# A change to a kernel

A Trainium2 kernel in raw Bass. Each change is traced through the code before it is run; then its result is given, and at the end why.

## The inputs

From the reference program:

~~~python
kernel_name = 'mk_flamingo_gated_d2_seqx_r8_b98d10'
~~~

The reference program's inputs, by name, type and shape:

~~~text
x: float32 [32, 128, 128]
ctx_1024: float32 [32, 128, 128]
g_xattn: float32 [2]
g_ffn: float32 [2]
L0_xattn_Wq: float32 [128, 128]
L0_xattn_bq: float32 [128]
L0_xattn_Wk: float32 [128, 128]
L0_xattn_bk: float32 [128]
L0_xattn_Wv: float32 [128, 128]
L0_xattn_bv: float32 [128]
L0_xattn_Wo: float32 [128, 128]
L0_xattn_bo: float32 [128]
L0_ffn_ln_scale: float32 [128]
L0_ffn_ln_bias: float32 [128]
L0_ffn_attn_w: float32 [128, 128]
L0_ffn_attn_b: float32 [128]
L0_ffn_gate_w: float32 [8, 128]
L0_ffn_w1: float32 [8, 128, 512]
L0_ffn_b1: float32 [8, 512]
L0_ffn_w2: float32 [8, 512, 128]
L0_ffn_b2: float32 [8, 128]
L0_ffn_next_w: float32 [128, 128]
L0_ffn_next_b: float32 [128]
L1_xattn_Wq: float32 [128, 1024]
L1_xattn_Wk: float32 [128, 1024]
L1_xattn_Wv: float32 [128, 1024]
L1_xattn_Wo: float32 [1024, 128]
L1_xattn_bo: float32 [128]
L1_ffn_router_w: float32 [8, 128]
L1_ffn_gate_w: float32 [8, 352, 128]
L1_ffn_up_w: float32 [8, 352, 128]
L1_ffn_down_w: float32 [8, 128, 352]
~~~

## The kernel

This version passes the check below. Parts that the changes do not touch are left out, as marked.

~~~python
from contextlib import ExitStack
import numpy as np
import concourse.bass as bass
from concourse import mybir
ALU = mybir.AluOpType
ACT = mybir.ActivationFunctionType
F32 = mybir.dt.float32
F16 = mybir.dt.float16
BF16 = mybir.dt.bfloat16
I32 = mybir.dt.int32
AX = mybir.AxisListType
P = 128
B = 32
PAIRS = B // 2
H = 16
D0 = P // H
G = 32
# ... lines 18 to 30 left out
SPLIT = 2 * E * I1 + 2 * H * HD1
# ... lines 32 to 43 left out
def prepare(nc, ctx, normed, raw, A, k):
    def sb(name, shape, dt=F32):
        return ctx.enter_context(nc.sbuf_tensor(name, shape, dt))
# ... lines 47 to 50 left out
    k.ident = sb("ident", [P, P])
    k.gates = sb("gates", [P, 4])
    k.tg = sb("tg", [P, 4])
    k.pick_half = sb("pick_half", [P, H // 2, P], BF16)
    k.stack_sel = sb("stack_sel", [P, 4, H, 4, D0], F16)
    k.w0T_hi = sb("w0T_hi", [P, 3, P], F16)
# ... lines 57 to 63 stand in the diff
    k.ffn_cols = sb("ffn_cols", [P, 4])
    k.b1 = sb("b1", [P, E, H0])
    k.b2 = sb("b2", [P, E])
    k.w1 = sb("w1", [P, E, H0 * P])
    k.w2 = sb("w2", [P, E, H0, P])
    k.M = sb("M", [P, 2, H, P], F16)
# ... lines 70 to 84 left out
    k.bias_landed = ctx.enter_context(nc.semaphore("bias_landed"))
# ... lines 86 to 90 left out
    k.wvT = raw.enter_context(nc.sbuf_tensor("wvT", [P, H // 2, P], F32))
    k.wo1 = raw.enter_context(nc.sbuf_tensor("wo1", [P, H // 2, P], F32))
# ... lines 93 to 102 left out
    with ExitStack() as tmp:
        def tb(name, shape, dt=F32):
            return tmp.enter_context(nc.sbuf_tensor(name, shape, dt))
        def sem(name):
            return tmp.enter_context(nc.semaphore(name))
# ... lines 108 to 115 left out
        with nc.Block() as block:
            @block.sync
            def _(sp):
                for n, name in enumerate(("L0_xattn_Wq", "L0_xattn_Wk", "L0_xattn_Wv", "L0_xattn_Wo",
                                          "L0_ffn_attn_w", "L0_ffn_next_w")):
                    sp.dma_start(small[:, n, :], A[name]).then_inc(small_landed, 16)
                sp.dma_start(router[:, :], A["L1_ffn_router_w"]).then_inc(small_landed, 16)
                load_tokens(sp, A, k, 0, k.x_landed)
                sp.wait_ge(zeroed, 9)
                sp.dma_start(k.expert_rows[E * REGION:, :].rearrange("(j p) w -> p j w", p=P),
                             k.empty_row[:, :].rearrange("p (a w) -> p a w", a=1).broadcast_to([P, LISTED - B, ROW])).then_inc(k.rows_cleared, 16)
            @block.gpsimd
            def _(pool):
# ... lines 129 to 134 left out
                for n, copies in enumerate((slice(0, 4, 2), slice(1, 4, 2), slice(0, 2), slice(2, 4))):
                    part = k.stack_sel[:, n, :, copies, :]
                    nc.gpsimd.affine_select(out=part, in_=part, compare_op=ALU.not_equal, fill=1.0, base=0,
                                            pattern=[[-D0, H], [0, 2], [-1, D0]], channel_multiplier=1)\
# ... lines 139 to 142 left out
                                            fill=1.0, base=-G * r, pattern=[[-1, 4], [0, P]], channel_multiplier=1)\
                        .then_inc(const_ready, 1)
                    pool.wait_ge(const_ready, 7 + r)
            @block.scalar
            def _(act):
                for g, name in enumerate(("g_xattn", "g_ffn")):
# ... lines 149 to 155 stand in the diff
                nc.scalar.activation(k.tg[:, :], k.gates[:, :], ACT.Tanh).then_inc(tg_ready, 1)
                for n, t in ((4, k.attn_wT), (5, k.next_wT)):
                    act.wait_ge(moved_ready, n + 1)
                    nc.scalar.activation(t[:, :], banks[n][:, 0:P], ACT.Copy).then_inc(copied, 1)
                act.wait_ge(moved_ready, 7)
                nc.scalar.activation(k.routerT[:, :], banks[6][:, 0:E], ACT.Copy).then_inc(copied, 1)
# ... lines 162 to 171 left out
            def _(dve):
# ... lines 173 to 197 left out
                nc.vector.tensor_scalar(k.wo0[:, :], banks[3][:, 0:P], k.tg[:, 0:1], None, ALU.mult).then_inc(split_hi, 1)
# ... lines 199 to 203 left out
def on_all(v):
    return v.rearrange("(a n) -> a n", a=1).broadcast_to([P, v.shape[0]])
def column(v):
    return v.rearrange("(p a) -> p a", a=1)
# ... lines 208 to 211 left out
def load_tokens(sp, A, k, n, landed):
    some = slice(n * (B // LOADS), (n + 1) * (B // LOADS))
    sp.dma_start(k.x_sb[:, some, 0:P], A["x"][some].rearrange("b t d -> t b d")).then_inc(landed, 16)
    sp.dma_start(k.ctx_sb[:, some, :], A["ctx_1024"][:, some]).then_inc(landed, 16)
def load_weights(nc, sp, A, k, batches_done):
    ffn0 = 0
    at = 0
    for name, width in (("L1_ffn_gate_w", E * I1), ("L1_ffn_up_w", E * I1), ("L1_xattn_Wq", H * HD1), ("L1_xattn_Wk", H * HD1)):
        sp.dma_start(k.w_raw[:, at:at + width], A[name]).then_inc(k.split_landed, 16)
        at += width
    for t, name in ((k.wvT, "L1_xattn_Wv"), (k.wo1, "L1_xattn_Wo")):
        sp.dma_start(t[:, :, :], A[name].rearrange("(j p) n -> p j n", p=P)).then_inc(k.late_landed, 16)
    for n, name in enumerate(("L0_ffn_ln_scale", "L0_ffn_ln_bias", "L0_ffn_attn_b", "L0_ffn_next_b")):
        sp.dma_start(k.ffn_cols[:, n:n + 1], column(A[name])).then_inc(k.ffn0_landed, 16)
        ffn0 += 16
    sp.wait_ge(batches_done, 6)
    sp.dma_start(k.w1[:, :, :], A["L0_ffn_w1"].rearrange("e d h -> d e h")).then_inc(k.ffn0_landed, 16)
    sp.dma_start(k.w2[:, :, :, :].rearrange("p e c n -> p (e c) n"),
                 A["L0_ffn_w2"].rearrange("e (c p) n -> p (e c) n", p=P)).then_inc(k.ffn0_landed, 16)
    sp.dma_start(k.b1[:, :, :].rearrange("p e c -> p (e c)"), A["L0_ffn_b1"]).then_inc(k.ffn0_landed, 16)
    sp.dma_start(k.b2[:, :], A["L0_ffn_b2"]).then_inc(k.ffn0_landed, 16)
# ... lines 233 to 239 left out
def load_rows(nc, sp, k, i, landed, before=None):
# ... lines 241 to 248 left out
class Norms:
    def __init__(self, nc, ctx, k):
        def sb(name, shape):
            return ctx.enter_context(nc.sbuf_tensor("n_" + name, shape, F32))
        def sem(name):
            return ctx.enter_context(nc.semaphore("n_" + name))
# ... lines 255 to 262 left out
        self.primed, self.bn_done, self.stats_ready, self.var_ready, self.rstd_ready, self.ready = map(
            sem, "primed bn_done stats_ready var_ready rstd_ready ready".split())
    def x(self, n):
        return self.k.x_sb[:, bass.ds(n, 1), 0:P].rearrange("p a n -> p (a n)")
    def prime(self):
        nc = self.nc
        nc.vector.memset(self.half[:, :, :], -0.5).then_inc(self.primed, 1)
        nc.vector.memset(self.carrier[:, 0:2], 0.0).then_inc(self.primed, 1)
    def statistics(self, dve, g, w, wait=True):
# ... lines 272 to 280 left out
        nc.vector.tensor_scalar(self.var[:, w, 0, :], self.stats[:, w, :, 1], EPS, None, ALU.add).then_inc(self.var_ready, 1)
        nc.vector.tensor_scalar(self.var[:, w, 1, :], self.stats[:, w, :, 1], 1.0 + EPS, EPS * EPS, ALU.mult, ALU.add).then_inc(self.var_ready, 1)
    def deviations(self, pool, g, w, wait=True):
# ... lines 284 to 287 left out
    def normalised(self, dve, g, w):
        dve.wait_ge(self.rstd_ready, g + 1)
        for s in range(2):
            for u in range(2):
                self.nc.vector.tensor_scalar(self.xn[:, w, s, u, :], self.x(2 * g + u), self.stats[:, w, u, 0:1], self.rstd[:, w, s, u:u + 1],
                                             ALU.subtract, ALU.mult).then_inc(self.ready, 1)
def normalise(nc, pool, stats, x_b, out, work, s, count):
    nc.gpsimd.tensor_tensor(work[:, 0:1], stats[:, 1:2], work[:, 3:4], ALU.add).then_inc(s, 1)
    nc.gpsimd.tensor_tensor(out, x_b, stats[:, 0:1].broadcast_to([P, P]), ALU.subtract).then_inc(s, 1)
# ... lines 297 to 299 left out
    return nc.gpsimd.tensor_tensor(out, out, work[:, 1:2].broadcast_to([P, P]), ALU.mult)
def first_attention(nc, A, k):
# ... lines 302 to 305 left out
    with ExitStack() as ctx:
        def sb(name, shape, dt=F32):
            return ctx.enter_context(nc.sbuf_tensor("l0_" + name, shape, dt))
        def sem(name):
            return ctx.enter_context(nc.semaphore("l0_" + name))
# ... lines 311 to 316 left out
        bias_row = sb("bias_row", [P, P])
# ... lines 318 to 321 left out
        stack = sb("stack", [P, DEEP, 2, 4, P], F16)
        V = sb("V", [P, 2, H, G])
        neg_max = k.norms.shared[:, 1, 0]
        neg_maxT = sb("neg_maxT", [P, P], BF16)
        probs = (k.downT[:, 0:2].rearrange("p c e n -> p (c e n)").rearrange("p (r n) -> p r n", r=R),
                 k.M[:, :, :, :].rearrange("p a h n -> p (a h n)").bitcast(F32).rearrange("p (r n) -> p r n", r=R))
# ... lines 328 to 341 stand in the diff
        def every_step(engine, step):
            for n in range(FIRST, DEEP * LOOP[0]):
                step(n, n, lambda ahead, n=n: 0 <= n + ahead < B)
            with engine.Fori(*LOOP) as i:
                for s in range(DEEP):
                    step(DEEP * i + s, DEEP * LOOP[0] + s, lambda ahead: True)
# ... lines 348 to 351 left out
        def folded_lo(dve, n):
            dve.wait_ge(k.M_hi_ready, n + 1)
            nc.vector.scalar_tensor_tensor(out=k.M_lo[:, there(n), :], in0=k.fold_bank[n][:, :].rearrange("p (h n) -> p h n", h=4), scalar=k.tg[:, 1:2],
                                           in1=k.M_hi[:, there(n), :], op0=ALU.mult, op1=ALU.subtract).then_inc(k.M_lo_ready, 1)
        k.folded_lo = folded_lo
        with nc.Block() as block:
            @block.sync
            def _(sp):
                for n in range(1, LOADS):
                    load_tokens(sp, A, k, n, tokens_landed)
                k.ffn0_total = load_weights(nc, sp, A, k, x_done)
                for e in range(E):
                    sp.dma_start(k.expert_rows[e * REGION:(e + 1) * REGION, :].rearrange("(j p) w -> p j w", p=P),
                                 k.empty_row[:, :].rearrange("p (a w) -> p a w", a=1).broadcast_to([P, REGION // P, ROW])).then_inc(k.rows_cleared, 16)
            @block.vector
            def _(dve):
                nc.vector.memset(taker[:, :], 0.0).then_inc(primed, 1)
                nc.vector.memset(work[:, :, 2:3], -0.5).then_inc(primed, 1)
                nc.vector.memset(carrier[:, 0:2], 0.0).then_inc(primed, 1)
                nc.vector.memset(work[:, :, 3:4], EPS).then_inc(primed, 1)
                dve.wait_ge(k.x_landed, FIRST_LOADS)
# ... lines 373 to 381 stand in the diff
                        dve.wait_ge(tokens_landed, TOKEN_LOADS)
                    if s >= 2:
                        dve.wait_ge(xn_ready, n - 1)
                    nc.vector.bn_stats(bn[:, s % 2, :], row(k.x_sb, n)).then_inc(bn_done, 1)
                    alone(nc, dve, carrier, bn_done, n + 1)
                    nc.vector.bn_aggr(stats[:, s % 2, :], bn[:, s % 2, :]).then_inc(stats_ready, 1)
                def transposed_lo(n):
                    dve.wait_ge(T_hi_ready, n + 1)
                    nc.vector.tensor_tensor(T_lo[:, :], front_bank[:, 0:P], T_hi[:, :], ALU.subtract).then_inc(T_lo_ready, 1)
                def projected_lo(n, s):
                    dve.wait_ge(qk_hi_ready, 2 * n + 2)
                    for m in range(2):
# ... lines 394 to 405 stand in the diff
                                            AX.X, ALU.max, negate=True).then_inc(max_ready, 1)
                def maxima_out(n):
                    dve.wait_ge(maxT_moved, n + 1)
                    nc.vector.tensor_copy(neg_maxT[:, :], misc_bank[:, 0:P]).then_inc(maxT_ready, 1)
                def divide(n):
                    O = sum_bank[:, :].rearrange("p (h g) -> p h g", g=G)
                    dve.wait_ge(sums_moved, n + 1)
                    nc.vector.reciprocal(inv[:, :], O[:, :, D0]).then_inc(inv_ready, 1)
                    dve.wait_ge(inv_ready, n + 1)
# ... lines 415 to 423 stand in the diff
                    nc.vector.tensor_tensor(row(k.x_sb, n), misc_bank[:, 2 * P:3 * P], row(k.x_sb, n), ALU.add).then_inc(x_done, 1)
                def step(n, s, live):
                    if live(3):
                        transposed_lo(n + 3)
                    if live(-3):
                        add_to_x(n - 3)
                    if live(1):
                        maxima(n + 1, s + 1, 0)
                    if live(0):
                        maxima_out(n)
                    if live(1):
                        maxima(n + 1, s + 1, 1)
                    if live(-2):
# ... lines 437 to 450 stand in the diff
                        if n == FIRST + 1:
                            prime()
                        if n == 0:
                            k.norms.prime()
                        if n in (B - 4, B - 3):
                            dve.wait_ge(k.norms.primed, 2)
# ... lines 457 to 465 left out
            def _(pool):
                pool.wait_ge(primed, 4)
                def step(n, s, live):
# ... lines 469 to 472 left out
                    if s + 5 >= 2:
                        pool.wait_ge(T_moved, b - 1)
                    normalise(nc, pool, stats[:, w, :], row(k.x_sb, b), xn[:, w, 0, :], work[:, w, :], norm_step, 3 * b).then_inc(xn_ready, 1)
                    nc.gpsimd.tensor_copy(row(k.cT_hi, b), row(k.ctx_sb, b)).then_inc(cT_hi_ready, 1)
                    pool.wait_ge(cT_hi_ready, b + 1)
# ... lines 478 to 484 stand in the diff
                    some = bass.ds(c * SPLIT_STEP, SPLIT_STEP)
                    nc.gpsimd.tensor_copy(k.w_hi[:, some], k.w_raw[:, some]).then_inc(w_hi_ready, 1)
                    pool.wait_ge(w_hi_ready, c + 1)
                    nc.gpsimd.tensor_tensor(k.w_lo[:, some], k.w_raw[:, some], k.w_hi[:, some], ALU.subtract)
                for n in range(FIRST, SPLIT_FROM):
# ... lines 490 to 495 left out
                for half in range(2):
                    nc.gpsimd.affine_select(out=k.pick_half[:, :, :], in_=k.pick_half[:, :, :], compare_op=ALU.not_equal,
                                            fill=1.0, base=-HD1 * half, pattern=[[-1, H // 2], [0, P]], channel_multiplier=1)\
                        .then_inc(k.picks_ready, 1)
                    pool.wait_ge(k.picks_ready, half + 1)
                pool.wait_ge(k.norms.primed, 2)
# ... lines 502 to 504 left out
            def _(act):
                act.wait_ge(primed, 4)
                nc.scalar.activation(carrier[:, 2:3], carrier[:, 0:1], ACT.Exp).then_inc(exp_done, R)
                act.wait_ge(k.bias_landed, BIAS_LOADS)
                def transposed_hi(n):
                    act.wait_ge(T_moved, n + 1)
                    nc.scalar.activation(T_hi[:, :], front_bank[:, 0:P], ACT.Copy).then_inc(T_hi_ready, 1)
                def projected_hi(n, s):
                    act.wait_ge(qk_done, n + 1)
                    for m in range(2):
                        nc.scalar.activation(qk_hi[:, s % 2, m, :], front_bank[:, (2 + m) * P:(3 + m) * P], ACT.Identity,
                                             bias=k.bias0[:, m:m + 1]).then_inc(qk_hi_ready, 1)
                def stacked(n, s, m, done, ready):
                    act.wait_ge(done, n + 1)
                    nc.scalar.activation(stack[:, s % DEEP, m].rearrange("p j n -> p (j n)"), stack_bank[:, :], ACT.Copy).then_inc(ready, 1)
# ... lines 520 to 525 stand in the diff
                def step(n, s, live):
                    if live(-1):
                        for r in (2, 3):
# ... lines 529 to 534 stand in the diff
                        for r in (0, 1):
# ... lines 536 to 541 stand in the diff
                        transposed_hi(n + 4)
                every_step(act, step)
                for n in range(4):
                    act.wait_ge(k.folded, n // 2 + 1)
                    nc.scalar.activation(k.M_hi[:, there(n), :], k.fold_bank[n][:, :].rearrange("p (h n) -> p h n", h=4), ACT.Identity, scale=k.tg[:, 1:2])\
                        .then_inc(k.M_hi_ready, 1)
            @block.tensor
            def _(pe):
                def transpose(n, s):
                    pe.wait_ge(xn_ready, n + 1)
                    if s >= 1:
                        pe.wait_ge(qk_lo_ready, 2 * n)
                    if s >= 4:
                        pe.wait_ge(V_ready, n - 3)
                    nc.tensor.transpose(front_bank[:, 0:P], xn[:, s % 2, 0, :], k.ident[:, :]).then_inc(T_moved, 1)
                def project(n, beside):
                    if not beside:
                        pe.wait_ge(T_lo_ready, n + 1)
                    pe.wait_ge(cT_ready, n + 1)
                    for m, (hi, lo) in enumerate(((T_hi[:, :], T_lo[:, :]), (row(k.cT_hi, n), row(k.cT_lo, n)))):
                        last = both_products(nc, front_bank[:, (2 + m) * P:(3 + m) * P],
                                             [(v[:, m, :], t) for v, t in ((k.w0T_hi, hi), (k.w0T_lo, hi), (k.w0T_hi, lo))])
                    last.then_inc(qk_done, 1)
                def project_values(n, s, beside):
                    if beside:
                        pe.wait_ge(T_lo_ready, n + 4)
                    else:
                        pe.wait_ge(qk_lo_ready, 2 * B)
                        pe.wait_ge(V_ready, n)
                    last = both_products(nc, front_bank[:, P:2 * P], [(row(t, n), v[:, 2, :]) for v, t in
                                                                      ((k.w0T_hi, k.cT_hi), (k.w0T_lo, k.cT_hi), (k.w0T_hi, k.cT_lo))])
                    last.then_inc(v_done, 1)
                def stack_up(n, s, m, done):
                    if m == 1:
                        pe.wait_ge(stack_q, n + 1)
                    elif s == 0:
                        pe.wait_ge(qk_lo_ready, 2 * n + 2)
# ... lines 579 to 582 left out
                def score_by_query(n, s, unit):
                    if unit == 0:
                        pe.wait_ge(stack_k, n + 1)
                    if s >= 1 or unit:
                        pe.wait_ge(max_ready, R * n + 2 * unit)
# ... lines 588 to 592 left out
                    last.then_inc(scored, 1)
                def transpose_maxima(n, s, beside):
                    if not beside:
                        pe.wait_ge(max_ready, R * n + R)
                    if s >= 3:
                        pe.wait_ge(x_done, n - 2)
                    nc.tensor.transpose(misc_bank[:, 0:P], neg_max[:, s % 2, :], k.ident[:, :]).then_inc(maxT_moved, 1)
                def score_by_key(n, s, unit):
                    if unit == 0:
                        pe.wait_ge(maxT_ready, n + 1)
                    pe.wait_ge(exp_done, R * n + R + 2 * unit)
                    for j in range(4):
                        for r in (2 * unit, 2 * unit + 1):
                            rows = slice(G * r, G * r + G)
                            nc.tensor.matmul(b_bank[r % 2][:, j * P:j * P + P], k.pick_strip[rows, j, :], neg_maxT[rows, :],
                                             start=j == 0, stop=False, tile_position=(G * r, 0), skip_group_check=True)
                    for j in range(4):
                        for r in (2 * unit, 2 * unit + 1):
                            rows = slice(G * r, G * r + G)
                            last = nc.tensor.matmul(b_bank[r % 2][:, j * P:j * P + P], stack[rows, s % DEEP, 1, j, :], stack[rows, s % DEEP, 0, j, :],
                                                    start=False, stop=j == 3, tile_position=(G * r, 0), skip_group_check=True)
                    last.then_inc(shifted, 1)
                def weigh(n, s, beside):
                    if not beside:
                        pe.wait_ge(exp_done, R * n + 2 * R)
                        pe.wait_ge(V_ready, n + 1)
                    for j in range(4):
                        for r in range(R):
                            last = nc.tensor.matmul(sum_bank[G * r:G * r + G, j * P:j * P + P], V[:, s % 2, 4 * j + r, :],
# ... lines 622 to 628 left out
                def transpose_heads(n, s, beside):
                    pe.wait_ge(heads_ready, n + 1)
                    if not beside and s >= 1:
                        pe.wait_ge(x_done, n)
                    nc.tensor.transpose(misc_bank[:, P:2 * P], heads_out[:, :], k.ident[:, :]).then_inc(heads_moved, 1)
                def project_heads(n):
                    pe.wait_ge(headsT_ready, n + 1)
                    nc.tensor.matmul(misc_bank[:, 2 * P:3 * P], headsT[:, :], k.wo0[:, :], start=True, stop=True).then_inc(projected, 1)
# ... lines 637 to 643 left out
                def step(n, s, live):
# ... lines 645 to 659 left out
                    if live(2):
                        stack_up(n + 2, s + 2, 0, q_stacked)
# ... lines 662 to 667 left out
                    if live(2):
                        stack_up(n + 2, s + 2, 1, k_stacked)
                    if live(-2):
                        transpose_heads(n - 2, s - 2, live(0))
                    if live(-1):
                        weigh(n - 1, s - 1, live(0))
                    if live(4):
                        transpose(n + 4, s + 4)
                    if live(-2):
                        project_heads(n - 2)
# ... lines 678 to 683 stand in the diff
        def sb(name, shape, dt=F32):
            return ctx.enter_context(nc.sbuf_tensor("f0_" + name, shape, dt))
        def sem(name):
            return ctx.enter_context(nc.semaphore("f0_" + name))
        unit = sb("unit", [P, 3])
# ... lines 689 to 695 left out
        names = ("primed T_moved T_ready attn_done xa_ready "
                 "hid_done hid_ready eo_done eo_ready next_done outT_ready back_done x_done").split()
        (primed, T_moved, T_ready, attn_done, xa_ready,
         hid_done, hid_ready, eo_done, eo_ready, next_done, outT_ready, back_done, x_done) = map(sem, names)
        with nc.Block() as block:
            @block.sync
            def _(sp):
                for c, (c0, rows) in enumerate(CHUNKS):
                    sp.dma_start(k.downT[0:rows, c, :, :].rearrange("p e n -> p (e n)"), A["L1_ffn_down_w"][c0:c0 + rows, :]).then_inc(k.down_landed, 16)
            @block.vector
            def _(dve):
                nc.vector.memset(unit[:, 0:1], 0.0).then_inc(primed, 1)
                nc.vector.memset(unit[:, 2:3], 0.0).then_inc(x_done, 2)
                dve.wait_ge(k.ffn0_landed, k.ffn0_total)
                def transposed(g, w):
                    dve.wait_ge(T_moved, g + 1)
                    nc.vector.tensor_copy(znT[:, w, 0, :], t_bank[:, 0:2 * P]).then_inc(T_ready, 1)
                    nc.vector.tensor_scalar(znT[:, w, 1, :], t_bank[:, 2 * P:4 * P], k.ffn_cols[:, 0:1], k.ffn_cols[:, 1:2],
                                            ALU.mult, ALU.add).then_inc(T_ready, 1)
                def attended(g, w):
                    dve.wait_ge(T_ready, 2 * g + 1)
                    dve.wait_ge(attn_done, g + 1)
                    nc.vector.scalar_tensor_tensor(out=xaT[:, :], in0=attn_bank[:, 0:2 * P], scalar=k.ffn_cols[:, 2:3],
                                                   in1=znT[:, w, 0, :], op0=ALU.add, op1=ALU.add).then_inc(xa_ready, 1)
                def add_to_x(g):
                    dve.wait_ge(back_done, g + 1)
                    for u in range(2):
                        nc.vector.scalar_tensor_tensor(out=norms.x(2 * g + u), in0=attn_bank[:, (2 + u) * P:(3 + u) * P], scalar=k.tg[:, 2:3],
                                                       in1=norms.x(2 * g + u), op0=ALU.mult, op1=ALU.add).then_inc(x_done, 1)
# ... lines 725 to 744 left out
            def _(act):
                act.wait_ge(primed, 1)
# ... lines 747 to 804 left out
def second_attention(nc, k):
    Q = 4
    with ExitStack() as ctx:
        def sb(name, shape, dt=F32):
            return ctx.enter_context(nc.sbuf_tensor("l1_" + name, shape, dt))
        def sem(name):
            return ctx.enter_context(nc.semaphore("l1_" + name))
# ... lines 812 to 817 left out
        bias_row = sb("bias_row", [P, P])
        T_hi = sb("T_hi", [P, P], F16)
        T_lo = sb("T_lo", [P, P], F16)
        qk_hi = sb("qk_hi", [P, 2, 2, H // 2, P], F16)
        qk_lo = sb("qk_lo", [P, 2, 2, H // 2, P], F16)
        qk = k.w1[:, 0:4, :].rearrange("p (u m) n -> p u m n", u=2)
        Z = sb("Z", [P, 2, H, P + 1])
        neg_max = sb("neg_max", [P, P])
        neg_maxT = sb("neg_maxT", [P, P], BF16)
        probs = sb("probs", [P, H, P])
        inv = sb("inv", [P, H])
# ... lines 829 to 842 left out
        before = sb("before", [P, P], BF16)
# ... lines 844 to 864 left out
        a_bank, b_bank, pv_bank = (
            [ctx.enter_context(nc.psum_tensor(f"l1_{name}{n}", [P, 512], F32)) for n in range(2)]
            for name in ("a", "b", "pv"))
        names = ("primed bn_done stats_ready norm_step xn_ready bias_added T_moved T_hi_ready T_lo_ready qk_done qk_ready qk_hi_ready qk_lo_ready "
                 "z_done Z_ready scored max_ready maxT_moved maxT_ready shifted exp_done pv_done inv_ready "
                 "summed x_done consts ones_ready rowsT_moved rowsT_ready routed chosen chose ranked placing slots_ready scattered "
                 "tiling ends_ready first_Z_ready row_primed row_summed row_stats_ready row_var_ready row_rstd_ready row_ready").split()
        (primed, bn_done, stats_ready, norm_step, xn_ready, bias_added, T_moved, T_hi_ready, T_lo_ready, qk_done, qk_ready, qk_hi_ready, qk_lo_ready,
         z_done, Z_ready, scored, max_ready, maxT_moved, maxT_ready, shifted, exp_done, pv_done, inv_ready,
# ... lines 874 to 877 left out
        first_T = [b_bank[0][:, n * P:n * P + P] for n in range(2)]
        first_qk = (qk_bank, b_bank[1], qk_bank, b_bank[1])
# ... lines 880 to 883 left out
        with nc.Block() as block:
# ... lines 885 to 892 left out
            def _(dve):
# ... lines 894 to 897 left out
                nc.vector.memset(carrier[:, 0:2], 0.0).then_inc(primed, 1)
                nc.vector.memset(work[:, :, 2:3], -0.5).then_inc(primed, 1)
                nc.vector.memset(work[:, :, 3:4], EPS).then_inc(primed, 1)
                dve.wait_ge(primed, 3)
                statistics(0, 0)
                statistics(1, 1)
                nc.vector.memset(neg_max[:, :], 0.0).then_inc(primed, 1)
                nc.vector.memset(Z[:, :, :, P:P + 1], 1.0).then_inc(primed, 1)
                nc.vector.tensor_scalar(bias_row[:, :], k.bo[:, 1, :], k.tg[:, 1:2], None, ALU.mult).then_inc(primed, 1)
                nc.vector.memset(taker[:, :], 0.0).then_inc(summed, 4)
                dve.wait_ge(summed, 4)
                nc.vector.memset(qk[:, 0, 0, 0:1], 0.0).then_inc(qk_lo_ready, 4)
# ... lines 910 to 914 left out
                def maxima(n, u, halves=range(2)):
                    dve.wait_ge(scored, 2 * n + u + 1)
                    for half in halves:
                        at = HD1 * half + Q * u
                        nc.vector.tensor_reduce(neg_max[:, at:at + Q], a_bank[half][:, :].rearrange("p (t n) -> p t n", t=Q),
                                                AX.X, ALU.max, negate=True).then_inc(max_ready, 1)
                def maxima_out(n):
                    dve.wait_ge(maxT_moved, n + 1)
                    nc.vector.tensor_copy(neg_maxT[:, :], a_bank[0][:, 0:P]).then_inc(maxT_ready, 1)
                def sums(n, w, m):
# ... lines 925 to 930 left out
                    for h, total in enumerate((row(k.x_sb, n), acc[:, w, 0:P])):
                        j = 2 * m + h
                        if m == 0 and h == 1:
                            dve.wait_ge(x_done, n + 1)
                            nc.vector.tensor_scalar(total, O[:, h, 0:P], inv[:, j:j + 1], None, ALU.mult).then_inc(summed, 1)
# ... lines 936 to 938 left out
                        nc.vector.scalar_tensor_tensor(out=total, in0=O[:, h, 0:P], scalar=inv[:, j:j + 1], in1=total,
                                                       op0=ALU.mult, op1=ALU.add).then_inc(summed, 1)
# ... lines 941 to 952 left out
                def rows_variances(j):
                    dve.wait_ge(row_stats_ready, 2 * j + 2)
                    nc.vector.tensor_scalar(row_var[:, :], row_stats[:, :, 1], EPS, None, ALU.add).then_inc(row_var_ready, 1)
                    nc.vector.tensor_scalar(row_mean[:, :], row_stats[:, :, 0], -1.0, None, ALU.mult).then_inc(row_var_ready, 1)
# ... lines 957 to 961 left out
                def each(t):
                    return t.rearrange("p (v a) -> p v a", a=1).broadcast_to([P, 2, E])
                def both(t):
                    return t.rearrange("p (a e) -> p a e", a=1).broadcast_to([P, 2, E])
                def choose(j, part):
# ... lines 967 to 971 left out
                    elif part == 2:
                        nc.vector.tensor_tensor(equal[:, :, :], equal[:, :, :], both(less8[:, :]), ALU.mult).then_inc(chosen, 1)
# ... lines 974 to 985 left out
                def put(j, part):
                    dve.wait_ge(placing, 5 * j + part + 1)
                    if part == 0:
                        nc.vector.tensor_tensor(place[:, :, :], ranks[:, 0:2, :], both(ends[:, :]), ALU.add).then_inc(placing, 1)
                    elif part == 1:
                        nc.vector.tensor_tensor(place[:, :, :], place[:, :, :], onehot[:, :, :], ALU.mult).then_inc(placing, 1)
                    elif part == 2:
                        nc.vector.tensor_reduce(slot[:, :], place[:, :, :], AX.X, ALU.add).then_inc(placing, 1)
                    else:
                        nc.vector.tensor_copy(slot_i[:, :], slot[:, :]).then_inc(slots_ready, 1)
                        nc.vector.tensor_tensor(ends[:, :], ends[:, :], ranks[:, 2, :], ALU.add).then_inc(placing, 1)
# ... lines 997 to 1001 left out
                dve.wait_ge(primed, 6)
# ... lines 1003 to 1107 left out
                then(nc.vector.scalar_tensor_tensor(out=tiles_i[:, :], in0=ends[0:1, :], scalar=float(P - 1), in1=region[0:1, :],
                                                    op0=ALU.add, op1=ALU.subtract))
                then(nc.vector.tensor_scalar(tiles_i[:, :], tiles_i[:, :], 7, None, ALU.arith_shift_right))
                then(nc.vector.tensor_copy(tiles[:, :], tiles_i[:, :]))
                nc.vector.tensor_scalar(skip[:, :], tiles[:, :], float(-P), float(REGION), ALU.mult, ALU.add).then_inc(ends_ready, 1)
                then(nc.vector.tensor_copy(upto[:, 0, 4:4 + E], tiles[:, :]))
                for n in range(3):
                    old, new, d = upto[:, n % 2], upto[:, 1 - n % 2], 2 ** n
                    then(nc.vector.tensor_tensor(new[:, 4:4 + E], old[:, 4:4 + E], old[:, 4 - d:4 - d + E], ALU.add))
                over_tiles = lambda t: t.rearrange("p (a e) -> p a e", a=1).broadcast_to([1, LISTED, E])
                dve.wait_ge(ends_ready, 2)
                then(nc.vector.tensor_tensor(passed[:, :, :], over_tiles(upto[:, 1, 4:4 + E]), tile_no[:, :, :], ALU.is_le))
                nc.vector.tensor_tensor(skipped[:, :, :], passed[:, :, :], over_tiles(skip[:, :]), ALU.mult).then_inc(ends_ready, 1)
                then(nc.vector.tensor_reduce(owner[:, :], passed[:, :, :], AX.X, ALU.add))
                dve.wait_ge(ends_ready, 3)
                nc.vector.tensor_reduce(offset[:, :], skipped[:, :, :], AX.X, ALU.add).then_inc(ends_ready, 1)
                then(nc.vector.scalar_tensor_tensor(out=digits[:, :, :], in0=owner[:, :].rearrange("p (s n) -> p s n", n=TILES_STEP), scalar=float(E - 1),
                                                    in1=digit[:, :].rearrange("p (a n) -> p a n", a=1).broadcast_to([1, LISTED // TILES_STEP, TILES_STEP]),
                                                    op0=ALU.min, op1=ALU.mult))
                dve.wait_ge(ends_ready, 4)
                nc.vector.scalar_tensor_tensor(out=k.tile_row[:, :], in0=tile_no[:, :, 0], scalar=float(P), in1=offset[:, :],
                                               op0=ALU.mult, op1=ALU.add).then_inc(ends_ready, 1)
                then(nc.vector.tensor_reduce(code[:, :], digits[:, :, :], AX.X, ALU.add))
                then(nc.vector.scalar_tensor_tensor(out=k.tile_expert[:, :], in0=code[:, 1:TILES // TILES_STEP + 1], scalar=float(E ** TILES_STEP),
                                                    in1=code[:, 0:TILES // TILES_STEP], op0=ALU.mult, op1=ALU.add))
                dve.wait_ge(ends_ready, 5)
            @block.gpsimd
            def _(pool):
                pool.wait_ge(primed, 3)
# ... lines 1137 to 1139 left out
                def take(column, semaphore, value):
                    pool.wait_ge(semaphore, value)
                    nc.gpsimd.tensor_tensor(taker[:, column:column + 1], taker[:, 0:1], taker[:, 0:1], ALU.add)
                def bias(n, column):
                    take(column, xn_ready, n + 1)
                    nc.gpsimd.tensor_tensor(row(k.x_sb, n), row(k.x_sb, n), bias_row[:, :], ALU.add).then_inc(bias_added, 1)
                def deviations(j):
# ... lines 1147 to 1149 left out
                    nc.gpsimd.tensor_tensor(rows[:, :, SHIFT], row_mean[:, :], rows[:, :, DEVIATION], ALU.mult).then_inc(row_ready, 1)
# ... lines 1151 to 1156 left out
                def rows_out(n, u, j=None):
# ... lines 1158 to 1160 left out
                    nc.gpsimd.tensor_tensor(rows[:, u, :].rearrange("p (a n) -> p a n", a=1), k.x_sb[:, bass.ds(n, 1), :],
                                            acc[:, u, :].rearrange("p (a n) -> p a n", a=1), ALU.add).then_inc(x_done, 1)
                def rests(n, w, first=False):
                    for u in range(2):
                        for m in range(2):
                            pool.wait_ge(qk_hi_ready, 3 + u if first else 4 * n + 2 * u + m + 1)
                            nc.gpsimd.tensor_tensor(qk_lo[:, w, m, Q * u:Q * u + Q].rearrange("p t n -> p (t n)"), qk[:, u, m, :],
                                                    qk_hi[:, w, m, Q * u:Q * u + Q].rearrange("p t n -> p (t n)"), ALU.subtract).then_inc(qk_lo_ready, 1)
# ... lines 1169 to 1188 left out
                pool.wait_ge(primed, 6)
# ... lines 1190 to 1202 left out
            def _(act):
                act.wait_ge(primed, 1)
                nc.scalar.activation(carrier[:, 2:3], carrier[:, 0:1], ACT.Exp).then_inc(exp_done, 4)
                def transposed_hi(n, source=tz_bank[:, 0:P]):
                    act.wait_ge(T_moved, n + 1)
                    nc.scalar.activation(T_hi[:, :], source, ACT.Copy).then_inc(T_hi_ready, 1)
                def projected(n, m, u):
                    act.wait_ge(qk_done, 4 * n + 2 * u + m + 1)
                    act.wait_ge(qk_lo_ready, 4 * n + 2 * u + m + 1)
                    nc.scalar.activation(qk[:, u, m, :], qk_bank[:, :], ACT.Copy).then_inc(qk_ready, 1)
                def projected_hi(n, w, m, u):
                    act.wait_ge(qk_ready, 4 * n + 2 * u + m + 1)
                    nc.scalar.activation(qk_hi[:, w, m, Q * u:Q * u + Q].rearrange("p t n -> p (t n)"), qk[:, u, m, :], ACT.Copy)\
                        .then_inc(qk_hi_ready, 1)
                def exponentials(n, u, half):
                    act.wait_ge(shifted, 2 * n + u + 1)
                    at = 2 * Q * u + Q * half
                    nc.scalar.activation(probs[:, at:at + Q, :].rearrange("p h n -> p (h n)"), b_bank[half][:, :], ACT.Exp,
                                         scale=float(HD1) ** -0.5).then_inc(exp_done, 1)
                def z_out(n, w, q):
                    act.wait_ge(z_done, Q * n + q + 1)
                    nc.scalar.activation(Z[:, w, Q * q:Q * q + Q, 0:P], tz_bank[:, :].rearrange("p (h n) -> p h n", h=Q), ACT.Copy)\
                        .then_inc(Z_ready, 1)
                for at, (m, u) in enumerate(FIRST_ORDER):
                    act.wait_ge(qk_done, at + 1)
                    if at == 0:
                        act.wait_ge(qk_lo_ready, 4)
                    nc.scalar.activation(qk[:, u, m, :], first_qk[at][:, :], ACT.Copy).then_inc(qk_ready, 1)
                    act.wait_ge(qk_ready, at + 1)
                    nc.scalar.activation(qk_hi[:, 0, m, Q * u:Q * u + Q].rearrange("p t n -> p (t n)"), qk[:, u, m, :], ACT.Copy).then_inc(qk_hi_ready, 1)
# ... lines 1233 to 1238 left out
                nc.scalar.activation(carrier[:, 2:3], carrier[:, 0:1], ACT.Copy).then_inc(Z_ready, Q)
# ... lines 1240 to 1266 left out
            def _(pe):
# ... lines 1268 to 1273 left out
                def project(n, m, u, first=None, bank=qk_bank):
# ... lines 1275 to 1287 left out
                    last.then_inc(qk_done, 1)
# ... lines 1289 to 1302 left out
                def score_by_query(n, w, u, wait=True):
                    pe.wait_ge(qk_hi_ready, 4 * n + 2 * u + 2 if wait else 3 + u)
                    if u:
                        pe.wait_ge(max_ready, 4 * n + 2)
                    elif wait:
                        pe.wait_ge(maxT_ready, n)
# ... lines 1309 to 1313 left out
                    last.then_inc(scored, 1)
                def transpose_maxima(n):
                    pe.wait_ge(max_ready, 4 * n + 4)
                    nc.tensor.transpose(a_bank[0][:, 0:P], neg_max[:, :], k.ident[:, :]).then_inc(maxT_moved, 1)
                def score_by_key(n, w, u):
                    if u == 0:
                        pe.wait_ge(maxT_ready, n + 1)
                    pe.wait_ge(exp_done, 4 * n + 2 * u + 4)
                    pe.wait_ge(qk_lo_ready, 4 * n + 2 * u + 6)
                    for t in range(Q):
                        for half, some in enumerate(HALVES):
                            nc.tensor.matmul(b_bank[half][:, t * P:t * P + P], k.pick_half[some, Q * u + t, :], neg_maxT[some, :],
                                             start=t == 0, stop=False, tile_position=(HD1 * half, 0), skip_group_check=True)
                    for key, query in ((qk_hi, qk_hi), (qk_lo, qk_hi), (qk_hi, qk_lo)):
                        for t in range(Q):
                            for half, some in enumerate(HALVES):
                                last = nc.tensor.matmul(b_bank[half][:, t * P:t * P + P], key[some, w, 1, Q * u + t, :], query[some, w, 0, Q * u + t, :],
                                                        start=False, stop=query is qk_lo and t == Q - 1, tile_position=(HD1 * half, 0), skip_group_check=True)
                    last.then_inc(shifted, 1)
# ... lines 1333 to 1367 left out
                project(0, 1, 1, first=0, bank=b_bank[1])
# ... lines 1369 to 1433 left out
def second_ffn(nc, k, out):
    U = TILES_STEP
    STEPS = TILES // U
    rows = k.x_sb
    with ExitStack() as ctx:
        def sb(name, shape, dt=F32):
            return ctx.enter_context(nc.sbuf_tensor("f1_" + name, shape, dt))
        def sem(name):
            return ctx.enter_context(nc.semaphore("f1_" + name))
# ... lines 1443 to 1468 left out
        with nc.Block() as block:
# ... lines 1470 to 1476 left out
            def _(dve):
# ... lines 1478 to 1485 left out
                def hidden(i, v, w):
                    dve.wait_ge(up_done, U * i + v + 1)
                    dve.wait_ge(silu_ready, U * i + v + 1)
                    nc.vector.tensor_tensor(hid[:, w, :], up_bank[w][:, 0:I1], silu[:, w, :], ALU.mult).then_inc(hid_ready, 1)
                def results(i, v, half_i, p):
# ... lines 1491 to 1495 left out
                    nc.vector.scalar_tensor_tensor(out=result[:, p, v, :], in0=out_bank[:, 0:P], scalar=k.tg[:, 3:4],
                                                   in1=row(U * i + v), op0=ALU.mult, op1=ALU.add).then_inc(result_ready, 1)
# ... lines 1498 to 1512 left out
            def _(pool):
                nc.gpsimd.memset(taker[:, :], 0.0).then_inc(taker_ready, 1)
                last_row = pool.to_reg(B * P - 1)
                def scatter(i, p):
                    last = isinstance(i, int) and i == STEPS - 1
                    pool.wait_ge(token_ready, i + 1)
                    for v in range(U):
                        if v == 0 or last:
                            pool.wait_ge(result_ready, U * i + (v + 1 if last else U))
                        if v == 0:
                            pool.wait_ge(taker_ready, i + 1)
                            nc.gpsimd.tensor_tensor(taker[:, 1:2], taker[:, 0:1], taker[:, 0:1], ALU.add).then_inc(taker_ready, 1)
# ... lines 1525 to 1533 left out
            def _(act):
# ... lines 1535 to 1543 left out
                def transposed_hi(i, p):
                    act.wait_ge(T_moved, U * i + U)
                    nc.scalar.activation(T_hi[:, p, :], t_bank[:, 0:U * P], ACT.Copy).then_inc(T_hi_ready, U)
                def first_hi(v):
                    act.wait_ge(T_moved, v + 1)
                    nc.scalar.activation(T_hi[:, 0, tile(v)], first_bank[v][:, 0:P], ACT.Copy).then_inc(T_hi_ready, 1)
# ... lines 1550 to 1552 left out
                def hidden_transposed(n, w):
                    act.wait_ge(hidT_moved, n + 1)
                    nc.scalar.activation(hidT[:, w, :], hT_bank[w][:, 0:WIDE], ACT.Copy).then_inc(hidT_ready, 1)
# ... lines 1556 to 1579 left out
            def _(pe):
                def experts(i):
                    packed = pe.value_load(k.tile_expert[0:1, bass.ds(i, 1)], min_val=0, max_val=E ** (2 * U) - 1)
                    values = [pe.snap((packed >> (3 * n)) & (E - 1)) for n in range(2 * U)]
# ... lines 1584 to 1657 left out
def kernel(**inputs):
# ... lines 1659 to 1661 left out
    arrays, A = {}, {}
# ... lines 1663 to 1669 left out
    for name in _NAMES:
# ... lines 1671 to 1673 left out
        A[name] = nc.dram_tensor("in_" + name, a.shape, mybir.dt.from_np(a.dtype), kind="ExternalInput").ap()
# ... lines 1675 to 1678 left out
~~~

## The check

Each version is built for the chip and then run in the instruction-level simulator with its race detector on. The run must end, and the outputs must be finite and agree with the reference within bounds. A version can fail by a data race, a semaphore race, a deadlock, NaN or inf, wrong values, a read of memory that it has not written, or a refusal by the build. The simulator fills memory that was never written with NaN and refuses most reads of bytes that still belong to an earlier tile.

## Change 1, to the kernel above

~~~diff
--- before.py
+++ after.py
@@ -57,7 +57,7 @@
     k.w0T_lo = sb("w0T_lo", [P, 3, P], F16)
     k.wo0 = sb("wo0", [P, P])
     k.bias0 = sb("bias0", [P, 3])
-    k.bv0 = sb("bv0", [P, P])
+    k.bv0 = sb("bv0", [P, 1])
     k.bo = sb("bo", [P, 2, P])
     k.attn_wT = sb("attn_wT", [P, P])
     k.next_wT = sb("next_wT", [P, P])
@@ -149,7 +149,7 @@
                     act.dma_start(k.gates[:, 2 * g:2 * g + 2], on_all(A[name])).then_inc(g_landed, 16)
                 for n, name in enumerate(("L0_xattn_bq", "L0_xattn_bk")):
                     act.dma_start(k.bias0[:, n:n + 1], column(A[name])).then_inc(k.bias_landed, 16)
-                act.dma_start(k.bv0[:, :], on_all(A["L0_xattn_bv"])).then_inc(k.bias_landed, 16)
+                act.dma_start(k.bv0[:, :], column(A["L0_xattn_bv"])).then_inc(k.bias_landed, 16)
                 for n, name in enumerate(("L0_xattn_bo", "L1_xattn_bo")):
                     act.dma_start(k.bo[:, n, :], on_all(A[name])).then_inc(k.bias_landed, 16)
                 act.wait_ge(g_landed, 32)
@@ -328,14 +328,15 @@
         sums = k.downT[:, 2].rearrange("p e n -> p (e n)")[:, 0:4 * P]
         inv = sb("inv", [P, H])
         heads_out, headsT = (k.norms.shared[:, 0, w, 1, :] for w in range(2))
+        bv_wide = heads_out
         *a_bank, stack_bank, front_bank = k.fold_bank
         b_bank = [ctx.enter_context(nc.psum_tensor(f"l0_b{n}", [P, 512], F32)) for n in range(2)]
         misc_bank, sum_bank = (ctx.enter_context(nc.psum_tensor(f"l0_{name}", [P, 512], F32)) for name in ("misc", "sum_bank"))
         names = ("primed bn_done stats_ready norm_step xn_ready cT_hi_ready cT_ready bias_added T_moved T_hi_ready T_lo_ready qk_done qk_hi_ready "
-                 "qk_lo_ready v_done V_ready q_stacked k_stacked stack_q stack_k scored max_ready maxT_moved maxT_ready shifted "
+                 "qk_lo_ready v_done V_ready bv_ready bv_projected q_stacked k_stacked stack_q stack_k scored max_ready maxT_moved maxT_ready shifted "
                  "exp_done pv_done sums_ready sums_moved inv_ready heads_ready heads_moved headsT_ready projected x_done tokens_landed w_hi_ready").split()
         (primed, bn_done, stats_ready, norm_step, xn_ready, cT_hi_ready, cT_ready, bias_added, T_moved, T_hi_ready, T_lo_ready, qk_done, qk_hi_ready,
-         qk_lo_ready, v_done, V_ready, q_stacked, k_stacked, stack_q, stack_k, scored, max_ready, maxT_moved, maxT_ready, shifted,
+         qk_lo_ready, v_done, V_ready, bv_ready, bv_projected, q_stacked, k_stacked, stack_q, stack_k, scored, max_ready, maxT_moved, maxT_ready, shifted,
          exp_done, pv_done, sums_ready, sums_moved, inv_ready, heads_ready, heads_moved, headsT_ready, projected, x_done, tokens_landed, w_hi_ready) = map(sem, names)
         def row(t, n):
             return t[:, bass.ds(n, 1), 0:P].rearrange("p a n -> p (a n)")
@@ -373,9 +374,12 @@
                 dve.wait_ge(primed, 4)
                 def prime():
                     dve.wait_ge(k.bias_landed, BIAS_LOADS)
-                    nc.vector.tensor_scalar(bias_row[:, :], k.bo[:, 0, :], k.tg[:, 0:1], None, ALU.mult).then_inc(primed, 1)
+                    nc.vector.tensor_copy(bv_wide[:, :], k.bv0[:, :].broadcast_to([P, P])).then_inc(bv_ready, 1)
                     nc.vector.memset(neg_max[:, :, :], 0.0).then_inc(primed, 1)
                     nc.vector.memset(V[:, :, :, :], 1.0).then_inc(primed, 1)
+                    dve.wait_ge(bv_projected, 1)
+                    nc.vector.scalar_tensor_tensor(out=bias_row[:, :], in0=k.bo[:, 0, :], scalar=k.tg[:, 0:1], in1=b_bank[0][:, 0:P],
+                                                   op0=ALU.mult, op1=ALU.add).then_inc(primed, 1)
                     dve.wait_ge(primed, 7)
                 def statistics(n, s):
                     if s == B // LOADS:
@@ -394,12 +398,6 @@
                         nc.vector.scalar_tensor_tensor(out=qk_lo[:, s % 2, m, :], in0=front_bank[:, (2 + m) * P:(3 + m) * P],
                                                        scalar=k.bias0[:, m:m + 1], in1=qk_hi[:, s % 2, m, :],
                                                        op0=ALU.add, op1=ALU.subtract).then_inc(qk_lo_ready, 1)
-                def values(n, s, beside):
-                    dve.wait_ge(v_done, n + 1)
-                    if beside:
-                        dve.wait_ge(qk_hi_ready, 2 * n + 8)
-                    nc.vector.tensor_tensor(V[:, s % 2, :, 0:D0], front_bank[:, P:2 * P].rearrange("p (h d) -> p h d", h=H),
-                                            k.bv0[:, :].rearrange("p (h d) -> p h d", h=H), ALU.add).then_inc(V_ready, 1)
                 def maxima(n, s, r):
                     dve.wait_ge(scored, 2 * n + r // 2 + 1)
                     nc.vector.tensor_reduce(neg_max[:, s % 2, G * r:G * r + 4], a_bank[r % 2][:, :].rearrange("p (j n) -> p j n", j=4),
@@ -415,9 +413,6 @@
                     nc.vector.tensor_tensor(heads_out[:, :].rearrange("p (h d) -> p h d", h=H), O[:, :, 0:D0],
                                             inv[:, :].rearrange("p (h a) -> p h a", a=1).broadcast_to([P, H, D0]), ALU.mult)\
                         .then_inc(heads_ready, 1)
-                def heads_transposed(n):
-                    dve.wait_ge(heads_moved, n + 1)
-                    nc.vector.tensor_copy(headsT[:, :], misc_bank[:, P:2 * P]).then_inc(headsT_ready, 1)
                 def add_to_x(n):
                     dve.wait_ge(projected, n + 1)
                     dve.wait_ge(bias_added, n + 1)
@@ -437,14 +432,10 @@
                         divide(n - 2)
                     if live(1):
                         maxima(n + 1, s + 1, 2)
-                    if live(0):
-                        values(n, s, live(3))
                     if live(3):
                         projected_lo(n + 3, s + 3)
                     if live(1):
                         maxima(n + 1, s + 1, 3)
-                    if live(-2):
-                        heads_transposed(n - 2)
                     if live(5):
                         statistics(n + 5, s + 5)
                     if isinstance(n, int):
@@ -478,7 +469,7 @@
                     nc.gpsimd.tensor_tensor(row(k.cT_lo, b), row(k.ctx_sb, b), row(k.cT_hi, b), ALU.subtract).then_inc(cT_ready, 1)
                     pool.wait_ge(xn_ready, b + 1)
                     if isinstance(b, int) and b == 0:
-                        pool.wait_ge(primed, 5)
+                        pool.wait_ge(primed, 7)
                     nc.gpsimd.tensor_tensor(taker[:, 1:2], taker[:, 0:1], taker[:, 0:1], ALU.add)
                     nc.gpsimd.tensor_tensor(row(k.x_sb, b), row(k.x_sb, b), bias_row[:, :], ALU.add).then_inc(bias_added, 1)
                 def split(c):
@@ -520,6 +511,16 @@
                 def exponentials(n, s, r):
                     act.wait_ge(shifted, 2 * n + r // 2 + 1)
                     nc.scalar.activation(probs[s % 2][:, r, :], b_bank[r % 2][:, :], ACT.Exp, scale=float(D0) ** -0.5).then_inc(exp_done, 1)
+                def values(n, s, beside):
+                    act.wait_ge(v_done, n + 1)
+                    if beside:
+                        act.wait_ge(qk_done, n + 4)
+                    if s == 0:
+                        act.wait_ge(primed, 7)
+                    nc.scalar.activation(V[:, s % 2, :, 0:D0], front_bank[:, P:2 * P].rearrange("p (h d) -> p h d", h=H), ACT.Copy).then_inc(V_ready, 1)
+                def heads_transposed(n):
+                    act.wait_ge(heads_moved, n + 1)
+                    nc.scalar.activation(headsT[:, :], misc_bank[:, P:2 * P], ACT.Copy).then_inc(headsT_ready, 1)
                 def sums_out(n):
                     act.wait_ge(pv_done, n + 1)
                     nc.scalar.activation(sums[:, :], sum_bank[:, :], ACT.Copy).then_inc(sums_ready, 1)
@@ -529,6 +530,8 @@
                             exponentials(n - 1, s - 1, r)
                     if live(2):
                         stacked(n + 2, s + 2, 0, q_stacked, stack_q)
+                    if live(0):
+                        values(n, s, live(3))
                     if live(3):
                         projected_hi(n + 3, s + 3)
                     if live(0):
@@ -536,6 +539,8 @@
                             exponentials(n, s, r)
                     if live(2):
                         stacked(n + 2, s + 2, 1, k_stacked, stack_k)
+                    if live(-2):
+                        heads_transposed(n - 2)
                     if live(-1):
                         sums_out(n - 1)
                     if live(4):
@@ -678,6 +683,8 @@
                 for n in range(WARM_UP):
                     nc.tensor.matmul(sum_bank[:, :], k.pick_strip[:, 0, :], k.pick_strip[:, :, :].rearrange("p j n -> p (j n)"),
                                      start=True, stop=True)
+                pe.wait_ge(bv_ready, 1)
+                nc.tensor.matmul(b_bank[0][:, 0:P], bv_wide[:, :], k.wo0[:, :], start=True, stop=True).then_inc(bv_projected, 1)
                 every_step(pe, step)
 def first_ffn(nc, A, k, norms):
     with ExitStack() as ctx:
~~~

### Trace

1. The hunks in order.
 - `k.bv0` shrinks from [P, P] to [P, 1].
 - Its DMA becomes `column(A["L0_xattn_bv"])`, still +16 on `bias_landed`.
 - `bv_wide = heads_out`; new semaphores `bv_ready`, `bv_projected`.
 - `prime()`: a broadcast copy into `bv_wide`, two memsets, a wait on `bv_projected`, then `bias_row` from `k.bo`, `k.tg` and `b_bank[0]`.
 - `values` and `heads_transposed` leave the vector engine; their calls go too.
 - Pool's wait for batch 0 becomes `primed` 7.
 - Scalar gains `values`, `heads_transposed` and two calls.
 - Tensor gains one matmul before `every_step`.

2. Algebra. The old V held v + bv. Each head is the probability-weighted sum divided by the sum of probabilities, so the bias adds exactly bv to the head output. Projection by `k.wo0` adds bv @ wo0 to every row. `k.wo0` is written as `tensor_scalar(k.wo0, banks[3], k.tg[:, 0:1], None, ALU.mult)`, so it already holds the gate. The matmul has lhsT = `bv_wide` with bv_wide[d, m] = bv[d], giving out[m, n] = sum over d of bv[d]·wo0[d, n], gated once. `bias_row` = bo·tg + that. The gate is applied once to each part, so the values agree.

3. Is the column order of bv consistent with wo0's rows? `heads_out` has columns h·D0 + d; `headsT` has those on partitions, and wo0 contracts over them. `column` puts element p on partition p. The old code viewed bv0 columns as (h d), the same order.

4. Names and lists. The names string has `V_ready bv_ready bv_projected q_stacked`, and the tuple has the same order. Two more semaphores: the total cannot be formed from the printed lines. Growth of two is small.

5. `primed` count. Four memsets give 4. `prime()` adds memset, memset and bias_row: 7. `dve.wait_ge(primed, 7)` stays. Waits at intermediate values: scalar and pool wait for 4, which only the first four can meet. Pool's old `primed` 5 meant bias_row came first; now bias_row is last, and pool waits for 7, which needs all three. No wait for 5 remains on a printed line.

6. Deadlock at start. `prime()` runs in the step with `n == FIRST + 1`. Tensor waits for `bv_ready` before `every_step`, so every transpose comes after it. FIRST is left out; `live(5)` for statistics suggests FIRST = -5. At n = -5 the vector engine runs statistics(0). live(3) is false at -5, since -5+3 = -2. At n = -4, `statistics(1)` then prime: no tensor-produced value is needed before. `transposed_lo(n+3)` first runs at n = -3. So bv_ready fires without waiting on tensor. `k.bias_landed` depends on DMA only. Tensor then runs the matmul and vector resumes. Does the vector engine hold anything tensor needs between? Tensor's wait is only `bv_ready`. No cycle.

7. Is statistics(1) dependent on pool? `xn_ready` waits apply at s >= 2. Pool at batch 0 waits `primed` 7 after its `xn_ready` for b = 0. Statistics(2) at n = -3 waits xn_ready >= 1, already given before pool's block. Closed.

8. bv_wide memory: `k.norms.shared[:, 0, 0, 1, :]`. `neg_max = k.norms.shared[:, 1, 0]` uses index 1 on the first axis, disjoint from index 0. The neg_max memset therefore does not touch it. The first write of heads_out is divide(0) at n = 2, which follows `sums_moved`, long after the tensor matmul. Vector already waited for `bv_projected`. `xn` is indexed separately. Its declaration is left out, but the heads_out name was already a separate region in this phase. headsT uses w = 1. The lines of Norms' own use are unchanged, examined in step 12.

9. b_bank[0] reuse. The matmul writes b_bank[0][:, 0:P]; vector reads after `bv_projected` 1. The next tensor write of b_bank[0] is `score_by_key(0, .., 0)`, which waits `exp_done` >= R (the priming activation) and `maxT_ready` >= 1. maxT_ready comes from `maxima_out(0)`, later in vector's order than the bias_row read, and prime ends with a wait for `primed` 7, so the read is complete. start=True at j == 0 resets the bits. Who owned the bank before? Tensor's prior block work is behind a Block end. Bank closed. The operand rule holds too: one PSUM input in the scalar_tensor_tensor, fp32 matmul on fp32 operands.

10. Reads of matmul operands: `bv_wide` complete by `bv_ready` 1; `k.wo0` written in the earlier block. `tensor_copy` with a broadcast of a [P,1] source is an access pattern of step 0; legal. `k.tg` is read likewise after an earlier block.

11. values on scalar. For n = 0: waits `v_done` 1; beside is live(3), so `qk_done` >= 4; s == 0 waits primed 7. Here s for n = 0 must be 0 in the loop numbering; n and s are equal in the unrolled part. V's memset to 1.0 is thus ordered before the scalar's write. The front_bank hazard: PSUM bank shared with tensor. The old wait `qk_hi_ready` >= 2n+8 meant projected_hi(n+3) had finished, which implied tensor's project(n+3) done, and it kept vector and scalar off one another. Now scalar reads values before projected_hi(n+3), so `qk_done` >= n+4 proves that project(n+3) finished writing front_bank. Does tensor write front_bank while scalar reads V? Next is transpose(n+4), with `V_ready` >= n+1 when s+4 >= 4. Closed. Vector reads of front_bank: transposed_lo(n+3) completes before project(n+3), by `T_lo_ready`. projected_lo(n+3) waits `qk_hi_ready` 2(n+3)+2, after both projected_hi, which come after values on scalar's in-order queue. Closed.

12. Is project_values before project(n+3) or after? Its beside wait is `T_lo_ready` n+4; either way scalar waits both. With beside false (n = 29, 30, 31): tensor waits `qk_lo_ready` 2B and `V_ready` n; scalar waits v_done. No vector reader remains. V buffer reuse: writing V[s%2] for n needs weigh(n-2) complete. Before, vector's divide(n-2) preceded values(n) in step n and waited `sums_moved` n-1. Now scalar's sums_out(n-2), in step n-1, waits `pv_done` n-1 and precedes values(n). Closed. The reader of V, weigh(n), waits V_ready n+1 when not beside; when beside it waits elsewhere, seemingly nothing: exp_done and V_ready are skipped. In step n+1 beside, score_by_key(n+1) unit 0 waits exp_done R(n+1)+R = 4n+8, exponentials(n, r=3) being scalar step n+1. Values(n) in step n precedes it on scalar, strict FIFO completion, and transpose(n+4) in step n already waited V_ready. Closed.

13. heads_transposed on scalar at n-2: waits `heads_moved` n-1. misc_bank: could scalar's read meet another engine? Vector's maxima_out(n) reads misc_bank[:, 0:P] when `maxT_moved` n+1; tensor writes misc in transpose_maxima(n), then in transpose_heads(n-2). Formerly both readers were vector, in order. In step n tensor issues transpose_heads(n-2) after score_by_key(n), whose unit 0 waits `maxT_ready` n+1. So maxima_out(n) finished before heads_moved. transpose_maxima(n+1) on tensor waits `max_ready` R(n+2) when not beside. When beside, the `max_ready` wait is the one in `score_by_query(n+2)` unit 0, whose call is in left-out lines; previously maxima(n+1, 3) preceded heads_transposed in vector order, so no printed wait of max_ready protected it either. project_heads(n-2) waits `headsT_ready`, issued at step n end, before tensor's step n+1, so the transpose and maxima_out(n+1) follow. add_to_x(n-2) at n+1 waits projected. Closed.

14. headsT reuse: heads_transposed(n-2) overwrites headsT while project_heads(n-3) reads. x_done is not waited on by scalar, but heads_moved n-1 follows project_heads(n-3) in tensor order, in-order completion. The race detector sees the semaphore from the later tensor instruction. heads_out overwrite: divide(n-2) needs transpose_heads(n-3) done. Vector formerly waited heads_moved in heads_transposed(n-3); now add_to_x(n-3), before divide(n-2) in the same step, waits `projected` n-2, after it on tensor. Closed.

15. Deadlock in the loop: scalar places heads_transposed(n-2) after exponentials(n, 0..1) and stacked k, before sums_out(n-1). Tensor: score_by_key(n), stack k, transpose_heads(n-2), weigh(n-1), transpose(n+4) waiting V_ready n+1, set early in scalar's step, project_heads. Heads_ready needs divide(n-2), whose sums_moved come from sums_out(n-2), step n-1. values(n) needs v_done and qk_done n+4 in tensor's step n; those sit in left-out lines before stack. score_by_key(n) unit 0 needs exp_done 4n+4 from exponentials(n-1, 3), scalar's first item. If project_values stood after score_by_key unit 1, which needs exp_done 4n+6 from exponentials after values, it would lock; projected_hi(n+3) already stood before those, but project_values' position is left out. stack_bank and the printed order do not settle it.

16. The riskiest new accesses are the scalar read of V's bank and that unseen order; `pe.wait_ge(V_ready, n - 3)` and `act.wait_ge(qk_done, n + 4)` close the first. Nothing printed fails. The forecast is a pass.

Verdict before the run: it passes the check (chance of passing: 80 in 100).

### Result

The version passed the check. It also gave the right result on a Trainium2 chip.

## Why change 1 passed

A near version failed with a data race:

~~~text
PsumBankConflict: PSUM bank conflict (core 0): Activation READ(fold_bank3) and the earlier PE WRITE(fold_bank3) both use PSUM bank 3, partitions 0-31, and nothing orders them: the earlier instruction is PE instruction #112 and engine Activation is only synchronized with PE instructions through #106.
Prior Instruction I-1662 :  PE Matmult out=[dt.float32@fold_bank3_set+384:[[512, 128], [1, 128]]] in=[dt.float16@cT_set+4736:[[8704, 128], [1, 128]], dt.float16@w0T_hi_set+128:[[384, 128], [1, 128]]] start_tensor_calc=False stop_tensor_calc=True tile_size=(128, 128) tile_position=(0, 0)  update:S[l0_qk_done]++1
[cut]
~~~

From that version to this one:

~~~diff
--- before.py
+++ after.py
@@ -512,6 +512,8 @@
                     act.wait_ge(shifted, 2 * n + r // 2 + 1)
                     nc.scalar.activation(probs[s % 2][:, r, :], b_bank[r % 2][:, :], ACT.Exp, scale=float(D0) ** -0.5).then_inc(exp_done, 1)
-                def values(n, s):
+                def values(n, s, beside):
                     act.wait_ge(v_done, n + 1)
+                    if beside:
+                        act.wait_ge(qk_done, n + 4)
                     if s == 0:
                         act.wait_ge(primed, 7)
@@ -530,5 +532,5 @@
                         stacked(n + 2, s + 2, 0, q_stacked, stack_q)
                     if live(0):
-                        values(n, s)
+                        values(n, s, live(3))
                     if live(3):
                         projected_hi(n + 3, s + 3)
~~~

The riskiest place is `values`, moved to the scalar engine. It reads `front_bank[:, P:2 * P]`, while `project(n + 3)` writes columns 256 to 511 of the same bank. `act.wait_ge(v_done, n + 1)` covers only `project_values`. `act.wait_ge(qk_done, n + 4)` also covers `project(n + 3)`, the (n+4)th increment of `qk_done`. The next tensor write, `transpose(n + 4)`, waits for `V_ready` n+1.

The near version lacks the `qk_done` wait. Its message names `fold_bank3`, which is `front_bank` by the unpacking of `k.fold_bank`. Offset 384 is `(2 + m) * P` at m = 1, and the write updates `l0_qk_done`. Activation was synchronized only through PE #106. #112 is six later, which fits six products of `project` after the last product of `stack_up` for `q_stacked`. The reader is likely `values`, since the message names only the bank.

The rule that decides is in the message: two engines on one PSUM bank and partitions need an order, even at different columns. The Trainium skill's PSUM page agrees per bank × quadrant. The old vector version was protected by `dve.wait_ge(qk_hi_ready, 2 * n + 8)`, met only after both `projected_hi(n+3)` activations, hence after `project(n+3)`.

The trace in hindsight. The forecast was right. Step 11 decided it: the `qk_done` wait covers `project(n+3)`, `V_ready` n+1 holds back `transpose(n+4)`. False: step 8, Norms' use "examined in step 12"; step 12 treats only `project_values` and V, so that use was never examined. False: step 16, "V's bank"; V is SBUF, the bank is `front_bank`. Step 6 guesses FIRST = -5; steps 8, 13 and 15 rest on left-out lines. The pass settles step 15's doubt: `project_values` does not stand where it locks. The near message fits step 12's open question, `project_values` before `project(n+3)`. Step 13 omits `add_to_x(n-3)`, also a `misc_bank` reader; `divide(n-2)` follows it, and `heads_ready` orders it before `transpose_heads(n-2)`.

To carry over. When a PSUM read moves to another engine, list every tensor write to that bank up to the read, other columns included, and check that the new engine's waits cover the last of them, not just the write that produced the data.
